# A change to a kernel

A Trainium2 kernel in raw Bass for eight cores. Each change is traced through the code before it is run; then its result is given, and at the end why.

## The inputs

The reference program's inputs, by name, type and shape, before any split over the cores:

~~~text
L0_attn_hidden_states: float32 [4, 2048, 2048]
L0_attn_Wq: float32 [2048, 2048]
L0_attn_bq: float32 [2048]
L0_attn_Wk: float32 [512, 2048]
L0_attn_bk: float32 [512]
L0_attn_Wv: float32 [512, 2048]
L0_attn_bv: float32 [512]
L0_attn_Wo: float32 [2048, 2048]
L0_ffn_down_w: float32 [2048, 1024]
L0_ffn_down_b: float32 [1024]
L0_ffn_up_w: float32 [1024, 2048]
L0_ffn_up_b: float32 [2048]
L0_ffn_router_w: float32 [2048, 8]
L0_ffn_router_b: float32 [8]
L0_ffn_shared_w1: float32 [1024, 1024]
L0_ffn_shared_b1: float32 [1024]
L0_ffn_shared_w2: float32 [1024, 1024]
L0_ffn_shared_b2: float32 [1024]
L0_ffn_core_w: float32 [2048, 2048]
L0_ffn_core_b: float32 [2048]
L0_ffn_e0_w1: float32 [1024, 1024]
L0_ffn_e0_b1: float32 [1024]
L0_ffn_e0_w2: float32 [1024, 1024]
L0_ffn_e0_b2: float32 [1024]
L0_ffn_e1_w1: float32 [1024, 2048]
L0_ffn_e1_b1: float32 [2048]
L0_ffn_e1_w2: float32 [2048, 1024]
L0_ffn_e1_b2: float32 [1024]
L0_ffn_e2_w1: float32 [1024, 3072]
L0_ffn_e2_b1: float32 [3072]
L0_ffn_e2_w2: float32 [3072, 1024]
L0_ffn_e2_b2: float32 [1024]
L0_ffn_e3_w1: float32 [1024, 4096]
L0_ffn_e3_b1: float32 [4096]
L0_ffn_e3_w2: float32 [4096, 1024]
L0_ffn_e3_b2: float32 [1024]
L0_ffn_e4_w1: float32 [1024, 1024]
L0_ffn_e4_b1: float32 [1024]
L0_ffn_e4_w2: float32 [1024, 1024]
L0_ffn_e4_b2: float32 [1024]
L0_ffn_e5_w1: float32 [1024, 2048]
L0_ffn_e5_b1: float32 [2048]
L0_ffn_e5_w2: float32 [2048, 1024]
L0_ffn_e5_b2: float32 [1024]
L0_ffn_e6_w1: float32 [1024, 3072]
L0_ffn_e6_b1: float32 [3072]
L0_ffn_e6_w2: float32 [3072, 1024]
L0_ffn_e6_b2: float32 [1024]
L0_ffn_e7_w1: float32 [1024, 4096]
L0_ffn_e7_b1: float32 [4096]
L0_ffn_e7_w2: float32 [4096, 1024]
L0_ffn_e7_b2: float32 [1024]
~~~

## The kernel

This version passes the check below.

~~~python
import numpy as np
import ml_dtypes
import concourse.bass as bass
import concourse.mybir as mybir
from concourse.bass_utils import run_bass_kernel_spmd
F32 = mybir.dt.float32
BF16 = mybir.dt.bfloat16
I32 = mybir.dt.int32
AF = mybir.ActivationFunctionType
ALU = mybir.AluOpType
AX = mybir.AxisListType
HID = 2048
T = 1024
L = 1024
NE = 8
HE = [1024, 2048, 3072, 4096, 1024, 2048, 3072, 4096]
NCH = [h // 128 for h in HE]
CH_BASE = np.cumsum([0] + NCH).tolist()
NCH_TOT = sum(NCH)
EPS_ATTN = 1e-6
EPS_LN = 1e-5
CAP = [448, 320, 256, 192, 448, 320, 256, 192]
STRIDE = 1032
GROUPS = [(e, g) for e in range(NE) for g in range(HE[e] // 1024)]
NG = len(GROUPS)
WQ0, WO0, DN0, SW1, CO0 = 2, 6, 10, 12, 13
EX0 = 17
SW2 = EX0 + 2 * NG
UP0 = SW2 + 1
NBLK = UP0 + 2
class Count:
    def __init__(self, handle):
        self.h = handle
        self.v = 0
class Lane:
    def __init__(self, count):
        self.count = count
        self.q = []
        self.seen = {}
    def after(self, *toks):
        for tok in toks:
            if tok is None:
                continue
            c, val = tok
            if self.seen.get(id(c), 0) >= val:
                continue
            self.seen[id(c)] = val
            self.q.append(lambda eng, h=c.h, val=val: eng.wait_ge(h, val))
    def do(self, fn, *toks):
        self.after(*toks)
        self.q.append(fn)
    def step(self, fn, *toks):
        self.after(*toks)
        c = self.count
        c.v += 1
        self.q.append(lambda eng, h=c.h: fn(eng).then_inc(h, 1))
        return (c, c.v)
    def dma(self, c, out, in_, *toks):
        self.after(*toks)
        c.v += 16
        self.q.append(lambda eng, h=c.h: eng.dma_start(out, in_).then_inc(h, 16))
        return (c, c.v)
    def branch(self, count):
        kept = (self.q, self.seen, self.count)
        self.q, self.seen, self.count = [], dict(self.seen), count
        return kept
    def join(self, kept, flag):
        body = self.q
        self.q, self.seen, self.count = kept
        def run_if(eng):
            reg = eng.value_load(flag)
            with eng.If(reg > 0):
                for it in body:
                    it(eng)
        self.q.append(run_if)
    def run(self, eng):
        for it in self.q:
            it(eng)
def build_nc():
    C = CAP
    nc = bass.Bass("TRN2", target_bir_lowering=False,
                   detect_race_conditions=False)
    def din(name, shape, dt=F32):
        return nc.dram_tensor(name, list(shape), dt, kind="ExternalInput")
    wts = din("wts", (NBLK, 4, 128, 2048))
    x4 = din("x4", (4, 4, 128, 2048))
    bq_t = din("bq_t", (128, 16))
    bk_b = din("bk_b", (128, 512))
    bv_b = din("bv_b", (128, 512))
    down_b_t = din("down_b_t", (128, 8))
    up_b_t = din("up_b_t", (128, 16))
    core_b_t = din("core_b_t", (128, 16))
    b1_t = din("b1_t", (128, NCH_TOT + 8))
    b2all = din("b2all", (9, L))
    rw32 = din("rw32", (128, 512))
    rb_b = din("rb_b", (128, 64))
    cst_f = din("cst_f", (128, 488))
    cst_h = din("cst_h", (128, 384), BF16)
    sel_h = din("sel_h", (48, 2048), BF16)
    out = nc.dram_tensor("out", [HID, T], F32, kind="ExternalOutput")
    xg = nc.dram_tensor("xg", [NE * STRIDE, L], BF16, kind="Internal")
    yd = nc.dram_tensor("yd", [NE * STRIDE, L], F32, kind="Internal")
    import contextlib
    stx = contextlib.ExitStack()
    def sb(name, shape, dt):
        return stx.enter_context(nc.sbuf_tensor(name, list(shape), dt))
    def cnt(name):
        return Count(stx.enter_context(nc.semaphore(name)))
    bank = [stx.enter_context(nc.psum_tensor(f"bk{i}", [128, 512], F32))
            for i in range(8)]
    bankh = [b.bitcast(BF16) for b in bank]
    rA = sb("rA", (128, 16384), F32)
    rB = sb("rB", (128, 8192), F32)
    rC = sb("rC", (128, 8192), F32)
    rD = sb("rD", (128, 4096), F32)
    rE = sb("rE", (128, 4096), F32)
    rS = sb("rS", (128, 4096), F32)
    ms = sb("ms", (128, 6144), F32)
    smx = sb("smx", (128, 528), F32)
    def hv(t):
        return t[:].bitcast(BF16)
    slot = {
        "A0": hv(rA)[:, 0:8192], "A1": hv(rA)[:, 8192:16384],
        "A2": hv(rA)[:, 16384:24576], "A3": hv(rA)[:, 24576:32768],
        "B0": hv(rB)[:, 0:8192], "B1": hv(rB)[:, 8192:16384],
        "C0": hv(rC)[:, 0:8192], "C1": hv(rC)[:, 8192:16384],
        "D": hv(rD), "E": hv(rE), "S": hv(rS),
    }
    cin = {k: [cnt(f"c{k}_{q}") for q in range(4)] for k in slot}
    bqs = sb("bqs", (128, 16), F32)
    dbs = sb("dbs", (128, 8), F32)
    ubs = sb("ubs", (128, 16), F32)
    cbs = sb("cbs", (128, 16), F32)
    bsum = sb("bsum", (128, 16), F32)
    b1s = sb("b1s", (128, NCH_TOT + 8), F32)
    rbb = sb("rbb", (128, 64), F32)
    cf = sb("cf", (128, 488), F32)
    ch = sb("ch", (128, 384), BF16)
    epsc = sb("epsc", (128, 1), F32)
    wc = sb("wc", (128, 256), BF16)
    gat = sb("gat", (128, 16), F32)
    slt = sb("slt", (128, 16), I32)
    flg = sb("flg", (128, 1), I32)
    matf = cf[:, 0:128]
    selr = cf[:, 128:136]
    w8c = cf[:, 136:200]
    nct = cf[:, 200:264]
    sbase = cf[:, 264:336]
    capc = cf[:, 336:344]
    wct = cf[:, 344:472]
    idb = ch[:, 0:128]
    trib = ch[:, 128:256]
    oneb = ch[:, 256:384]
    kvaug = hv(smx)[:, 0:520]
    ksel = hv(smx)[:, 520:776]
    rws = smx[:, 0:512]
    def msl(a, n=512):
        return ms[:, a:a + n]
    cPE, cAC, cDV, cPO = cnt("cPE"), cnt("cAC"), cnt("cDV"), cnt("cPO")
    c_ld = cnt("c_ld")
    c_zf = cnt("c_zf")
    c_sel = cnt("c_sel")
    c_rw = cnt("c_rw")
    c_xr = [cnt(f"c_xr{i}") for i in range(4)]
    c_sc = cnt("c_sc")
    c_lx = [cnt(f"c_lx{i}") for i in range(4)]
    c_ys = [cnt(f"c_ys{i}") for i in range(4)]
    c_ga = [cnt(f"c_ga{i}") for i in range(2)]
    c_rr = cnt("c_rr")
    c_out = cnt("c_out")
    pe, ac, dv, po, sp = Lane(cPE), Lane(cAC), Lane(cDV), Lane(cPO), Lane(None)
    def load(name, blk, *free):
        po.after(*free)
        return [po.dma(cin[name][q], slot[name][:, q * 2048:(q + 1) * 2048],
                       wts.ap()[blk, q]) for q in range(4)]
    bfree = [None] * 8
    def mm(o, lt, r, a, z, skip=False):
        return lambda e: e.matmul(o, lt, r, start=a, stop=z,
                                  skip_group_check=skip)
    def tp(o, i, idn):
        return lambda e: e.transpose(o, i, idn)
    def act(o, i, f, bias=None, scale=None):
        kw = {}
        if bias is not None:
            kw["bias"] = bias
        if scale is not None:
            kw["scale"] = scale
        return lambda e: e.activation(o, i, f, **kw)
    def tt(o, a, b, op):
        return lambda e: e.tensor_tensor(o, a, b, op)
    def ts(o, a, s1, s2, o1, o2=None):
        if o2 is None:
            return lambda e: e.tensor_scalar(o, a, s1, None, o1)
        return lambda e: e.tensor_scalar(o, a, s1, s2, o1, o2)
    def stt(o, a, s, b, o1, o2):
        return lambda e: e.scalar_tensor_tensor(o, a, s, b, o1, o2)
    def cp(o, i):
        return lambda e: e.tensor_copy(o, i)
    def mset(o, val):
        return lambda e: e.memset(o, val)
    wk, xb, wv = [], [[], [], [], []], []
    for q in range(4):
        cs = slice(q * 2048, (q + 1) * 2048)
        wk.append(po.dma(cin["D"][q], slot["D"][:, cs], wts.ap()[0, q]))
        xb[2].append(po.dma(cin["A2"][q], slot["A2"][:, cs], x4.ap()[2, q]))
        wv.append(po.dma(cin["E"][q], slot["E"][:, cs], wts.ap()[1, q]))
    for b in (3, 0, 1):
        for q in range(4):
            cs = slice(q * 2048, (q + 1) * 2048)
            xb[b].append(po.dma(cin[f"A{b}"][q], slot[f"A{b}"][:, cs],
                                x4.ap()[b, q]))
    bkb, bvb = msl(0), msl(512)
    for s_, d_ in [(bk_b, bkb), (bv_b, bvb), (bq_t, bqs[:]), (down_b_t, dbs[:]),
                   (up_b_t, ubs[:]), (core_b_t, cbs[:]), (b1_t, b1s[:]),
                   (rb_b, rbb[:]), (cst_f, cf[:]), (cst_h, ch[:])]:
        t_ld = sp.dma(c_ld, d_, s_.ap())
    sel = ms[0:48, 4096:5120].bitcast(BF16)
    t_sel = sp.dma(c_sel, sel, sel_h.ap())
    zy = rC[:, 0:1024]
    zt = hv(rC)[:, 0:1024]
    dv.do(mset(epsc[:, 0:1], EPS_LN))
    t_zm = dv.step(mset(zy, 0.0))
    for e in range(NE):
        for r0 in range(0, C[e], 128):
            t_zf = sp.dma(c_zf, xg.ap()[e * STRIDE + r0:e * STRIDE + r0 + 128, :],
                          zt, t_zm)
    skr = [hv(rB)[:, i * 512:(i + 1) * 512] for i in range(8)]
    vr = [hv(rB)[:, 4096 + i * 520:4096 + (i + 1) * 520] for i in range(8)]
    ones4d = hv(rB)[:, 4096:4096 + 8 * 520].rearrange(
        "p (s g c) -> p s g c", g=4, c=130)[:, :, :, 128:130]
    t_one = dv.step(mset(ones4d, 1.0))
    t1 = [msl(1024), msl(1536)]
    t2 = [msl(2048), msl(2560)]
    t3 = [msl(3072), msl(3584)]
    t_sk = [None] * 16
    t_kv = [None] * 16
    t3_tok = [None, None]
    t2_tok = [None, None]
    def kv_evict(s, kb, vb, tk, tv):
        i = s % 2
        ring_free = t_kv[s - 8] if s >= 8 else None
        dv.after(t_ld)
        a = dv.step(tt(t1[i], bank[kb][:], bkb, ALU.add), tk)
        bfree[kb] = a
        m = dv.step(ts(t2[i], t1[i], 0.0, None, ALU.min), a, t2_tok[i])
        x = ac.step(act(t3[i], t2[i], AF.Exp), m, t3_tok[i])
        t2_tok[i] = x
        vd = vr[s % 8].rearrange("p (g c) -> p g c", c=130)[:, :, 0:128]
        v = dv.step(tt(vd, bank[vb][:].rearrange("p (g c) -> p g c", c=128),
                       bvb.rearrange("p (g c) -> p g c", c=128), ALU.add),
                    tv, ring_free, t_one)
        bfree[vb] = v
        t_sk[s] = dv.step(stt(skr[s % 8], t1[i], 0.0, t3[i], ALU.max, ALU.add),
                          x)
        t3_tok[i] = t_sk[s]
    def kv_state(s):
        pe.after(t_sk[s])
        if s == 0:
            pe.after(bfree[6], bfree[7])
        for g in range(4):
            f = mm(bank[6 + g // 2][:, (g % 2) * 130:(g % 2) * 130 + 129],
                   skr[s % 8][:, g * 128:(g + 1) * 128],
                   vr[s % 8][:, g * 130:g * 130 + 129],
                   s == 0 and g % 2 == 0, s == 15, True)
            if g == 3:
                t_kv[s] = pe.step(f)
            else:
                pe.do(f)
    xs = lambda b, jc, s: slot[f"A{b}"][:, jc * 512 + s * 128:
                                        jc * 512 + s * 128 + 128]
    wkc = lambda jc: slot["D"][:, jc * 512:(jc + 1) * 512]
    wvc = lambda jc: slot["E"][:, jc * 512:(jc + 1) * 512]
    tks, tvs = [None] * 4, [None] * 4
    for q in range(4):
        for wsl, wt, b0, tt_ in ((wkc, wk, 0, tks), (wvc, wv, 4, tvs)):
            pe.after(wt[q], xb[2][q])
            for s in range(4):
                for jc in range(4 * q, 4 * q + 4):
                    f = mm(bank[b0 + s][:], xs(2, jc, s), wsl(jc),
                           jc == 0, jc == 15)
                    if jc == 15:
                        tt_[s] = pe.step(f)
                    else:
                        pe.do(f)
    t_x2done = tvs[3]
    for s in range(4):
        kv_evict(s, s, 4 + s, tks[s], tvs[s])
    kv_next = 0
    t_x3done = None
    for n, b in enumerate((3, 0, 1)):
        pe.after(*xb[b])
        for s4 in range(4):
            s = 4 + 4 * n + s4
            kb = 2 * (s % 3)
            toks = []
            for wsl, bi in ((wkc, kb), (wvc, kb + 1)):
                pe.after(bfree[bi])
                for jc in range(16):
                    f = mm(bank[bi][:], xs(b, jc, s4), wsl(jc), jc == 0, jc == 15)
                    if jc == 15:
                        toks.append(pe.step(f))
                    else:
                        pe.do(f)
            kv_evict(s, kb, kb + 1, toks[0], toks[1])
            while kv_next <= s - 3:
                kv_state(kv_next)
                kv_next += 1
            if s == 7:
                t_x3done = toks[1]
    t_kvw = toks[1]
    sp.after(t_x2done)
    for e in range(NE):
        for r0 in range(C[e], STRIDE, 128):
            m = min(128, STRIDE - r0)
            t_zf = sp.dma(c_zf, yd.ap()[e * STRIDE + r0:e * STRIDE + r0 + m, :],
                          zy[0:m, :])
    QS = ["S", "A2", "A3", "C1"]
    wq = [None] * 4
    wq[0] = load("S", WQ0)
    wq[3] = load("C1", WQ0 + 3)
    wq[1] = load("A2", WQ0 + 1, t_x2done)
    wq[2] = load("A3", WQ0 + 2, t_x3done)
    OS = ["D", "E", "S", "B0"]
    wo = [None] * 4
    wo[0] = load("D", WO0, t_kvw)
    wo[1] = load("E", WO0 + 1, t_kvw)
    sq = lambda th, h: slot[f"B{th}"][:, h * 512:(h + 1) * 512]
    at = lambda th, h: slot[f"C{th}"][:, h * 512:(h + 1) * 512]
    rdn = [ms[0:48, 5120:5376].bitcast(BF16), ms[0:48, 5376:5632].bitcast(BF16)]
    rcp = ms[0:16, 5632:6144]
    bcs = [msl(0), msl(512)]
    dv.do(mset(ms[0:48, 5120:5632], 0.0))
    t_sq = [[None] * 16, [None] * 16]
    t_rd = [None, None]
    t_bcs = [None, None]
    t_ksel = None
    def kv_finish():
        for g in range(4):
            c = dv.step(cp(kvaug[:, g * 130:g * 130 + 129],
                           bank[6 + g // 2][:, (g % 2) * 130:(g % 2) * 130 + 129]),
                        t_kv[15])
        z = dv.step(mset(ksel, 0.0))
        bfree[6] = bfree[7] = c
        dv.after(z, c)
        for h in range(16):
            g = h // 4
            k = dv.step(cp(ksel[:, 17 * h:17 * h + 1],
                           kvaug[:, g * 130 + 128:g * 130 + 129]))
        return k
    def den_mm(th, h):
        pe.after(t_sq[th][h], t_ksel)
        if h == 0:
            pe.after(bfree[6 + th])
        f = mm(bank[6 + th][0:16, :], ksel[:, h * 16:h * 16 + 16], sq(th, h),
               h == 0, h == 15)
        return pe.step(f)
    def rden(th, tok):
        a = dv.step(ts(rcp, bank[6 + th][0:16, :], EPS_ATTN, None, ALU.add), tok)
        bfree[6 + th] = a
        b = dv.step(lambda e: e.reciprocal(rcp, rcp), a)
        c = dv.step(cp(rdn[th][0:16, :], rcp), b)
        t_rd[th] = dv.step(tt(rdn[th][32:48, :], rcp, rdn[th][0:16, :],
                              ALU.subtract), c)
    def attn_head(th, h):
        b = pe.step(mm(bank[5][:], sel[:, h * 128:(h + 1) * 128], rdn[th],
                       True, True), t_rd[th], t_sel, bfree[5])
        n = pe.step(mm(bank[4][:], kvaug[:, (h // 4) * 130:(h // 4) * 130 + 128],
                       sq(th, h), True, True), bfree[4])
        c = ac.step(act(bcs[h % 2], bank[5][:], AF.Copy), b, t_bcs[h % 2])
        bfree[5] = c
        t = dv.step(tt(at(th, h), bank[4][:], bcs[h % 2], ALU.mult), n, c, t_zf,
                    q_last[3])
        bfree[4] = t_bcs[h % 2] = t
        return n, t
    t_at = [[None] * 16, [None] * 16]
    t1_tok = [None, None]
    q_last = [None] * 4
    nq = 0
    for th in range(2):
        for f_ in range(16):
            bi = nq % 3
            i = nq % 2
            blk = f_ // 4
            pe.after(bfree[bi], wq[blk][f_ % 4], *xb[th])
            for jc in range(16):
                f = mm(bank[bi][:],
                       slot[QS[blk]][:, (f_ % 4) * 2048 + jc * 128:
                                     (f_ % 4) * 2048 + jc * 128 + 128],
                       slot[f"A{th}"][:, jc * 512:(jc + 1) * 512],
                       jc == 0, jc == 15)
                if jc == 15:
                    tq = pe.step(f)
                else:
                    pe.do(f)
            if th == 1 and f_ % 4 == 3:
                q_last[blk] = tq
            if th == 0 and f_ == 0:
                while kv_next < 16:
                    kv_state(kv_next)
                    kv_next += 1
                t_ksel = kv_finish()
            r = ac.step(act(t1[i], bank[bi][:], AF.Relu, bias=bqs[:, f_:f_ + 1]),
                        tq, t1_tok[i], t3_tok[i])
            m = dv.step(ts(t2[i], bank[bi][:], bqs[:, f_:f_ + 1], 0.0, ALU.add,
                           ALU.min), r, t2_tok[i])
            bfree[bi] = m
            x = ac.step(act(t3[i], t2[i], AF.Exp), m, t3_tok[i])
            t2_tok[i] = x
            ring_free = t_kv[15]
            t_sq[th][f_] = dv.step(tt(sq(th, f_), t1[i], t3[i], ALU.add), x,
                                   ring_free)
            t1_tok[i] = t3_tok[i] = t_sq[th][f_]
            nq += 1
            if f_ >= 2:
                td = den_mm(th, f_ - 2)
            if th == 1 and f_ >= 1:
                t_at[0][f_ - 1] = attn_head(0, f_ - 1)
        if th == 0:
            pend = [14, 15]
            for h in pend:
                td = den_mm(0, h)
            rden(0, td)
    t_at[0][15] = attn_head(0, 15)
    for h in (14, 15):
        td = den_mm(1, h)
    rden(1, td)
    t_qdone = tq
    wo[2] = load("S", WO0 + 2, q_last[0])
    wo[3] = load("B0", WO0 + 3, t_at[0][15][0], t_kv[15])
    y1 = lambda th, oc: rA[:, th * 8192 + oc * 512:th * 8192 + oc * 512 + 512]
    x2b = lambda th, oc: slot[f"B{1 - th}"][:, oc * 512:(oc + 1) * 512]
    gx2 = lambda th, oc: slot[f"C{th}"][:, oc * 512:(oc + 1) * 512]
    xr = [[rA[:, 12288 + i * 512:12288 + (i + 1) * 512] for i in range(4)],
          [msl(1024 + i * 512) for i in range(4)]]
    S1 = [rA[:, 14336:14848], msl(4096)]
    S2 = [rA[:, 14848:15360], msl(4608)]
    sqt = [msl(3072), msl(3584)]
    mean, rstd = msl(0), msl(512)
    tmp = [msl(5120), msl(5632)]
    t_sqt = [t3_tok[0], t3_tok[1]]
    t_xr = [None] * 4
    t_stat = [None, None]
    t_x2 = [[None] * 16, [None] * 16]
    t_x2b = [[None] * 16, [None] * 16]
    t_gx2 = [[None] * 16, [None] * 16]
    t_tmp = [None, None]
    t_mr = None
    wo_done = [[None] * 4, [None] * 4]
    def ln_stats(s1, s2, toks, after_mean):
        a = pe.step(mm(bank[6][:], matf, s1, True, True), bfree[6], *toks)
        b = pe.step(mm(bank[7][:], matf, s2, True, True), bfree[7])
        c = dv.step(cp(mean, bank[6][:]), a, after_mean)
        d = dv.step(tt(rstd, mean, mean, ALU.mult), c)
        e = dv.step(tt(rstd, bank[7][:], rstd, ALU.subtract), b, d)
        bfree[6], bfree[7] = c, e
        f = ac.step(act(rstd, rstd, AF.Sqrt, bias=epsc[:, 0:1]), e)
        return dv.step(lambda en: en.reciprocal(rstd, rstd), f), b
    def ln1_tile(th, oc):
        i = oc % 2
        a = dv.step(tt(tmp[i], y1(th, oc), mean, ALU.subtract), t_stat[th],
                    t_tmp[i])
        b = dv.step(tt(y1(th, oc), tmp[i], rstd, ALU.mult), a)
        t_tmp[i] = b
        t_x2[th][oc] = b
        t_x2b[th][oc] = ac.step(act(x2b(th, oc), y1(th, oc), AF.Copy), b,
                                wo_done[1][3] if th == 1 else t_at[1][15][0])
        t_gx2[th][oc] = ac.step(act(gx2(th, oc), y1(th, oc), AF.Gelu),
                                wo_done[th][3])
    nw = 0
    ys2 = [None, None]
    for th in range(2):
        for oc in range(16):
            bi = nw % 3
            blk = oc // 4
            i = oc % 2
            rb = oc % 4
            xtok = sp.dma(c_xr[rb], xr[th][rb],
                          x4.ap()[th, oc // 4, :, (oc % 4) * 512:(oc % 4) * 512 + 512],
                          t_xr[rb], q_last[2] if th == 0 else None,
                          t1_tok[0], t1_tok[1], t2_tok[0], t2_tok[1])
            pe.after(bfree[bi], wo[blk][oc % 4])
            for fc in range(16):
                if oc == 0:
                    pe.after(t_at[th][fc][1])
                f = mm(bank[bi][:],
                       slot[OS[blk]][:, (oc % 4) * 2048 + fc * 128:
                                     (oc % 4) * 2048 + fc * 128 + 128],
                       at(th, fc), fc == 0, fc == 15)
                if fc == 15:
                    tw = pe.step(f)
                else:
                    pe.do(f)
            if oc % 4 == 3:
                wo_done[th][blk] = tw
            ty = dv.step(tt(y1(th, oc), bank[bi][:], xr[th][rb], ALU.add), tw, xtok)
            bfree[bi] = t_xr[rb] = ty
            tq2 = ac.step(act(sqt[i], y1(th, oc), AF.Square), ty, t_sqt[i])
            if oc == 0:
                q0 = tq2
            elif oc == 1:
                s1t = dv.step(tt(S1[th], y1(th, 0), y1(th, 1), ALU.add), ty)
                s2t = dv.step(tt(S2[th], sqt[0], sqt[1], ALU.add), q0, tq2)
                t_sqt = [s2t, s2t]
            else:
                s1t = dv.step(tt(S1[th], S1[th], y1(th, oc), ALU.add), ty, s1t)
                s2t = dv.step(tt(S2[th], S2[th], sqt[i], ALU.add), tq2, s2t)
                t_sqt[i] = s2t
            nw += 1
            if th == 0:
                t_at[1][oc] = attn_head(1, oc)
            elif oc == 0:
                t_stat[0], _ = ln_stats(S1[0], S2[0], ys2[0], t_at[1][15][1])
            else:
                ln1_tile(0, oc - 1)
        ys2[th] = (s1t, s2t)
    ln1_tile(0, 15)
    dn = [load("D", DN0, wo_done[1][0]), load("E", DN0 + 1, wo_done[1][1])]
    t_rw = sp.dma(c_rw, rws, rw32.ap(), t_at[1][15][0])
    lgt = [msl(1024), msl(1536)]
    t_lg = [None, None]
    t_lgm = [None] * 8
    def router(th):
        pe.after(bfree[5], t_rw)
        for jc in range(16):
            q = jc % 4
            f = mm(bank[5][32 * q:32 * q + 32, :], rws[:, jc * 32:(jc + 1) * 32],
                   y1(th, jc), jc < 4, jc >= 12)
            pe.after(t_x2[th][jc])
            tr = pe.step(f)
        t_lg[th] = dv.step(cp(lgt[th], bank[5][:]), tr)
        bfree[5] = t_lg[th]
    def logits(th):
        if th == 0:
            pe.after(bfree[4])
        for k in range(4):
            ti = 4 * th + k
            t_lgm[ti] = pe.step(mm(bank[4][:, ti * 8:(ti + 1) * 8],
                                   lgt[th][:, k * 128:(k + 1) * 128], selr,
                                   ti == 0, ti == 7, True), t_lg[th])
    gT = lambda th, lc: slot["S"][:, th * 4096 + lc * 512:
                                  th * 4096 + (lc + 1) * 512]
    t_gT = [[None] * 8, [None] * 8]
    dn_last = [None, None]
    nd = 0
    def down_tile(th, lc):
        nonlocal nd
        bi = nd % 3
        blk = lc // 4
        pe.after(bfree[bi], dn[blk][lc % 4])
        for jc in range(16):
            pe.after(t_x2b[th][jc])
            f = mm(bank[bi][:],
                   slot["DE"[blk]][:, (lc % 4) * 2048 + jc * 128:
                                   (lc % 4) * 2048 + jc * 128 + 128],
                   x2b(th, jc), jc == 0, jc == 15)
            if jc == 15:
                td = pe.step(f)
            else:
                pe.do(f)
        dn_last[blk] = td
        t_gT[th][lc] = ac.step(act(gT(th, lc), bank[bi][:], AF.Gelu,
                                   bias=dbs[:, lc:lc + 1]), td,
                               wo_done[1][2])
        bfree[bi] = t_gT[th][lc]
        nd += 1
        return td
    grow = lambda ti: hv(ms)[:, ti * 1024:(ti + 1) * 1024]
    t_gr = [None] * 8
    def grow_tile(ti):
        th, k = ti // 4, ti % 4
        bi = 6 + ti % 2
        pe.after(bfree[bi])
        for lc in range(8):
            t = pe.step(tp(bankh[bi][:, lc * 128:(lc + 1) * 128],
                           gT(th, lc)[:, k * 128:(k + 1) * 128], idb),
                        t_gT[th][lc])
        t_gr[ti] = dv.step(cp(grow(ti), bankh[bi][:]), t, t_lgm[7],
                           t_tmp[0], t_tmp[1])
        bfree[bi] = t_gr[ti]
    router(0)
    for lc in range(2):
        down_tile(0, lc)
    t_stat[1], _ = ln_stats(S1[1], S2[1], ys2[1], t_tmp[1])
    for oc in range(16):
        ln1_tile(1, oc)
    logits(0)
    for lc in range(2, 8):
        t_d0 = down_tile(0, lc)
    router(1)
    sw1 = load("B1", SW1, t_d0)
    down_tile(1, 4)
    logits(1)
    for lc in (5, 6, 7):
        down_tile(1, lc)
    co = [None] * 4
    co[0] = load("E", CO0, dn_last[1])
    def r3(a):
        return a.rearrange("p (t e) -> p t e", e=8)
    def rt(i):
        return ms[:, 5120 + i * 64:5184 + i * 64]
    def bc(a):
        return a.unsqueeze(2).to_broadcast((128, 8, 8))
    lg, e1, mk1, lg2, mk2, wk_, pr, Mf = [rt(i) for i in range(8)]
    sl = ms[:, 5632:5704]
    m1 = ms[:, 5704:5712]
    m2 = ms[:, 5712:5720]
    mx = ms[:, 5720:5728]
    sm = ms[:, 5728:5736]
    p1 = ms[:, 5736:5744]
    t_e = ms[:, 5744:5752]
    sf = ms[:, 5752:5768]
    ov = ms[:, 5768:5776]
    ovm = ms[:, 5776:5777]
    M9 = ms[:, 5780:5816].bitcast(BF16)
    cM = ms[:, 5816:5852].bitcast(BF16)
    cMf = ms[:, 5860:5932]
    def d1(fn, *toks):
        nonlocal t_r
        t_r = dv.step(fn, t_r, *toks)
        return t_r
    t_r = None
    def red(o, a, op):
        return lambda e: e.tensor_reduce(o, r3(a), AX.X, op)
    def routing():
        nonlocal t_r
        d1(tt(lg, bank[4][:, 0:64], rbb[:], ALU.add), t_lgm[7], t_tmp[0], t_tmp[1])
        bfree[4] = t_r
        d1(tt(lg, lg, nct, ALU.add))
        d1(red(m1, lg, ALU.max))
        d1(tt(r3(e1), r3(lg), bc(m1), ALU.is_ge))
        d1(tt(wk_, e1, w8c, ALU.mult))
        d1(red(mx, wk_, ALU.max))
        d1(tt(r3(mk1), r3(wk_), bc(mx), ALU.is_equal))
        d1(stt(lg2, mk1, -1e30, lg, ALU.mult, ALU.add))
        d1(red(m2, lg2, ALU.max))
        d1(tt(r3(e1), r3(lg2), bc(m2), ALU.is_ge))
        d1(tt(wk_, e1, w8c, ALU.mult))
        d1(red(mx, wk_, ALU.max))
        d1(tt(r3(mk2), r3(wk_), bc(mx), ALU.is_equal))
        d1(tt(r3(pr), r3(lg), bc(m1), ALU.subtract))
        x = ac.step(act(pr, pr, AF.Exp), t_r)
        a = dv.step(tt(t_e, m2, m1, ALU.subtract))
        x2 = ac.step(act(t_e, t_e, AF.Exp), a)
        d1(tt(Mf, mk1, mk2, ALU.add))
        d1(mset(cMf, 0.0))
        for t in range(1, 9):
            d1(tt(cMf[:, t * 8:t * 8 + 8], cMf[:, t * 8 - 8:t * 8],
                  Mf[:, t * 8 - 8:t * 8], ALU.add))
        d1(cp(cM, cMf))
        d1(mset(M9, 0.0))
        tm = d1(cp(M9[:, 0:64], Mf))
        pe.do(mm(bank[3][:, 0:72], oneb, cM, True, False), tm, bfree[3])
        tr = pe.step(mm(bank[3][:, 0:72], trib, M9, False, True))
        d1(red(sm, pr, ALU.add), x)
        d1(lambda e: e.reciprocal(sm, sm))
        d1(tt(p1, t_e, sm, ALU.mult), x2)
        d1(tt(p1, p1, sm, ALU.subtract))
        x3 = ac.step(act(t_e, p1, AF.Exp), t_r)
        d1(tt(sl, bank[3][:, 0:72], sbase, ALU.add), tr)
        d1(tt(ov, bank[3][:, 64:72], capc, ALU.subtract))
        bfree[3] = t_r
        d1(tt(wk_, mk1, sl[:, 0:64], ALU.mult))
        d1(red(sf[:, 0:8], wk_, ALU.add))
        d1(tt(wk_, mk2, sl[:, 0:64], ALU.mult))
        d1(red(sf[:, 8:16], wk_, ALU.add))
        t_sl = d1(cp(slt[:], sf))
        d1(lambda e: e.tensor_reduce(ovm, ov, AX.X, ALU.max))
        d1(ts(ovm, ovm, 0.0, None, ALU.max))
        t_fl = d1(cp(flg[:], ovm))
        d1(ts(sm, t_e, 1.0, None, ALU.add), x3)
        d1(lambda e: e.reciprocal(sm, sm))
        g0 = gat[:, 0:8]
        g1 = gat[:, 8:16]
        d1(ts(g0, sm, 10.0, None, ALU.mult))
        d1(tt(g1, g0, t_e, ALU.mult))
        d1(tt(r3(e1), r3(mk1), bc(g0), ALU.mult))
        d1(tt(r3(wk_), r3(mk2), bc(g1), ALU.mult))
        d1(tt(e1, e1, wk_, ALU.add))
        wc3 = wc[:].rearrange("p (t k) -> p t k", k=32)
        d1(cp(wc3[:, :, 8:24], wct.rearrange("p (t k) -> p t k", k=16)))
        t_wc = d1(ts(wc3[:, :, 0:8], r3(e1), -1.0, 10.0, ALU.mult, ALU.add))
        return t_sl, t_fl, t_wc
    for ti in range(4):
        grow_tile(ti)
    t_sl, t_fl, t_wc = routing()
    for lc in range(4):
        t_d1 = down_tile(1, lc)
    co[1] = load("D", CO0 + 1, dn_last[0])
    Us = lambda th, hc: slot["B0"][:, th * 4096 + hc * 512:
                                   th * 4096 + (hc + 1) * 512]
    t_Us = [[None] * 8, [None] * 8]
    nsh = 0
    for hc in range(8):
        for th in range(2):
            bi = nsh % 3
            pe.after(bfree[bi], sw1[hc // 2])
            for lc in range(8):
                f = mm(bank[bi][:],
                       slot["B1"][:, (hc // 2) * 2048 + lc * 256 + (hc % 2) * 128:
                                  (hc // 2) * 2048 + lc * 256 + (hc % 2) * 128 + 128],
                       gT(th, lc), lc == 0, lc == 7)
                pe.after(t_gT[th][lc])
                if lc == 7:
                    tz = pe.step(f)
                else:
                    pe.do(f)
            t_Us[th][hc] = ac.step(act(Us(th, hc), bank[bi][:], AF.Gelu,
                                       bias=b1s[:, NCH_TOT + hc:NCH_TOT + hc + 1]),
                                   tz, t_d1)
            bfree[bi] = t_Us[th][hc]
            nsh += 1
        if hc in (1, 3, 5, 7):
            grow_tile(4 + hc // 2)
    t_sh1 = tz
    for ti in range(8):
        for k in range(2):
            po.after(t_gr[ti], t_sl, t_zf)
            c_sc.v += 16
            def scat(e, ti=ti, k=k):
                return e.indirect_dma_start(
                    xg.ap(), bass.IndirectOffsetOnAxis(
                        ap=slt[:, k * 8 + ti:k * 8 + ti + 1], axis=0),
                    grow(ti), None).then_inc(c_sc.h, 16)
            po.do(scat)
    t_sc = (c_sc, c_sc.v)
    CS = ["E", "D", "B1", "E"]
    co[2] = load("B1", CO0 + 2, t_sh1)
    t_yc = [[None] * 16, [None] * 16]
    co_last = [None] * 4
    nco = 0
    for oc in range(16):
        blk = oc // 4
        for th in range(2):
            bi = nco % 3
            pe.after(bfree[bi], co[blk][oc % 4])
            for jc in range(16):
                pe.after(t_gx2[th][jc])
                f = mm(bank[bi][:],
                       slot[CS[blk]][:, (oc % 4) * 2048 + jc * 128:
                                     (oc % 4) * 2048 + jc * 128 + 128],
                       gx2(th, jc), jc == 0, jc == 15)
                if jc == 15:
                    tc = pe.step(f)
                else:
                    pe.do(f)
            t_yc[th][oc] = dv.step(tt(y1(th, oc), y1(th, oc), bank[bi][:],
                                      ALU.add), tc, t_x2b[th][oc], t_gx2[th][oc])
            bfree[bi] = t_yc[th][oc]
            nco += 1
        if oc % 4 == 3:
            co_last[blk] = tc
        if oc == 3:
            co[3] = load("E", CO0 + 3, co_last[0])
    RING = ["B1", "E", "C0", "C1"]
    ring_free = [co_last[2], co_last[3], co_last[3], co_last[3]]
    order = [(0, 0)]
    for g in range(1, NG):
        order += [(g, 0), (g - 1, 1)]
    order.append((NG - 1, 1))
    wex = {}
    npos = 0
    def next_load(blk):
        nonlocal npos
        s = npos % 4
        npos += 1
        return s, load(RING[s], blk, ring_free[s])
    landing = [hv(ms)[:, 8192 + i * 1024:8192 + (i + 1) * 1024] for i in range(4)]
    Yacc = [msl(i * 1024, 1024) for i in range(4)]
    XgT = lambda b, lc, n: slot["S"][:, b * 4096 + lc * 512:b * 4096 + lc * 512 + n]
    Ub = lambda b, hc, a, n: slot["D"][:, b * 4096 + hc * 512 + a:
                                       b * 4096 + hc * 512 + a + n]
    def tiles(e):
        return [(r0, min(128, C[e] - r0)) for r0 in range(0, C[e], 128)]
    nland = 0
    t_land = [t_r, t_r, t_r, t_r]
    land_of = {}
    def xg_load(e):
        nonlocal nland
        for r0, m in tiles(e):
            i = nland % 4
            nland += 1
            tok = sp.dma(c_lx[i], landing[i][0:m, :],
                         xg.ap()[e * STRIDE + r0:e * STRIDE + r0 + m, :],
                         t_sc, t_land[i])
            land_of[(e, r0)] = (i, tok)
            t_land[i] = None
            xg_tr_plan.setdefault(e, []).append((r0, m, i, tok))
    xg_tr_plan = {}
    xgt_free = [t_sh1, t_sh1]
    t_xgt = {}
    ntr = 0
    def xg_transpose(e, last_gr):
        nonlocal ntr
        b = e % 2
        toks = []
        for r0, m, i, tok in xg_tr_plan[e]:
            bi = 6 + ntr % 2
            ntr += 1
            pe.after(bfree[bi], tok)
            for lc in range(8):
                t = pe.step(tp(bankh[bi][:, lc * 128:lc * 128 + m],
                               landing[i][0:m, lc * 128:(lc + 1) * 128],
                               idb[0:m, 0:m]))
            t_land[i] = t
            dst = slot["S"][:, b * 4096:(b + 1) * 4096].rearrange(
                "p (l n) -> p l n", n=512)[:, :, r0:r0 + m]
            src = bankh[bi].rearrange("p (l n) -> p l n", n=128)[:, :, 0:m]
            c = dv.step(cp(dst, src), t, xgt_free[b], *last_gr)
            bfree[bi] = c
            toks.append(c)
        t_xgt[e] = toks
    u_free = [co_last[1], co_last[1]]
    t_U = {}
    nz = 0
    nm = 0
    def gemm1(gi):
        nonlocal nz
        e, g = GROUPS[gi]
        s, ck = wex[(gi, 0)]
        for hc in range(8):
            bi = nz % 3
            nz += 1
            pe.after(bfree[bi], ck[hc // 2], *t_xgt[e])
            for lc in range(8):
                a = (hc // 2) * 2048 + lc * 256 + (hc % 2) * 128
                f = mm(bank[bi][:, 0:C[e]], slot[RING[s]][:, a:a + 128],
                       XgT(e % 2, lc, C[e]), lc == 0, lc == 7)
                if lc == 7:
                    tz = pe.step(f)
                else:
                    pe.do(f)
            col = CH_BASE[e] + g * 8 + hc
            t_U[(gi, hc)] = ac.step(act(Ub(gi % 2, hc, 0, C[e]),
                                        bank[bi][:, 0:C[e]], AF.Gelu,
                                        bias=b1s[:, col:col + 1]),
                                    tz, u_free[gi % 2])
            bfree[bi] = t_U[(gi, hc)]
        ring_free[s] = tz
        if g == HE[e] // 1024 - 1:
            xgt_free[e % 2] = tz
    t_ydma = [t_sc, t_sc, t_sc, t_sc]
    ytile = {}
    ny = 0
    t_y = {}
    def gemm2(gi):
        nonlocal nm, ny
        e, g = GROUPS[gi]
        last = g == HE[e] // 1024 - 1
        s, ck = wex[(gi, 1)]
        if g == 0:
            for r0, m in tiles(e):
                ytile[(e, r0)] = ny % 4
                ny += 1
        for lh in range(2):
            for r0, m in tiles(e):
                bi = 3 + nm % 3
                nm += 1
                yb = ytile[(e, r0)]
                pe.after(bfree[bi], ck[2 * lh], ck[2 * lh + 1])
                for hc in range(8):
                    a = (2 * lh + hc // 4) * 2048 + (hc % 4) * 512
                    pe.after(t_U[(gi, hc)])
                    f = mm(bank[bi][0:m, :], Ub(gi % 2, hc, r0, m),
                           slot[RING[s]][:, a:a + 512], hc == 0, hc == 7)
                    if hc == 7:
                        tm = pe.step(f)
                    else:
                        pe.do(f)
                dst = Yacc[yb][0:m, lh * 512:(lh + 1) * 512]
                if g == 0:
                    t = dv.step(cp(dst, bank[bi][0:m, :]), tm, t_ydma[yb])
                else:
                    t = dv.step(tt(dst, dst, bank[bi][0:m, :], ALU.add), tm,
                                t_y[(yb, lh)])
                bfree[bi] = t
                t_y[(yb, lh)] = t
        ring_free[s] = tm
        u_free[gi % 2] = tm
        return last
    def y_store(e):
        for r0, m in tiles(e):
            yb = ytile[(e, r0)]
            t_ydma[yb] = sp.dma(c_ys[yb],
                                yd.ap()[e * STRIDE + r0:e * STRIDE + r0 + m, :],
                                Yacc[yb][0:m, :], t_y[(yb, 0)], t_y[(yb, 1)])
    xg_load(0)
    xg_transpose(0, ())
    xg_load(1)
    for idx, (gi, kind) in enumerate(order):
        blk = EX0 + 2 * gi + kind
        wex[(gi, kind)] = next_load(blk)
        e, g = GROUPS[gi]
        ng = HE[e] // 1024
        if kind == 0:
            gemm1(gi)
            if g == ng - 1 and e + 1 < NE:
                xg_transpose(e + 1, ())
                if e + 2 < NE:
                    xg_load(e + 2)
        else:
            if gemm2(gi):
                y_store(e)
    t_lastmm = u_free[(NG - 1) % 2]
    sw2s, sw2 = next_load(SW2)
    up0s, up0 = next_load(UP0)
    up1s, up1 = next_load(UP0 + 1)
    t_yall = list(t_ydma)
    fPE, fAC, fDV = cnt("fPE"), cnt("fAC"), cnt("fDV")
    f_w = [cnt(f"f_w{q}") for q in range(4)]
    f_x = [cnt(f"f_x{i}") for i in range(4)]
    f_y = [cnt(f"f_y{i}") for i in range(4)]
    for ln in (pe, ac, dv, po, sp):
        ln.after(t_fl, t_zf)
    kept = [ln.branch(c) for ln, c in ((pe, fPE), (ac, fAC), (dv, fDV),
                                       (po, None), (sp, None))]
    def beyond():
        fb = list(bfree)
        w_free = t_lastmm
        xt_free = None
        uf = None
        yf = list(t_yall)
        lf = list(t_land)
        nzz = 0
        def fload(blk):
            po.after(w_free)
            return [po.dma(f_w[q], slot["C1"][:, q * 2048:(q + 1) * 2048],
                           wts.ap()[blk, q]) for q in range(4)]
        for e in range(NE):
            for c0 in range(C[e], STRIDE, 512):
                n = min(512, STRIDE - c0)
                tl = [(r, min(128, n - r)) for r in range(0, n, 128)]
                xt = []
                for i, (r, m) in enumerate(tl):
                    row = e * STRIDE + c0 + r
                    tok = sp.dma(f_x[i], landing[i][0:m, :],
                                 xg.ap()[row:row + m, :], lf[i])
                    bi = 6 + i % 2
                    pe.after(fb[bi], tok)
                    for lc in range(8):
                        t = pe.step(tp(bankh[bi][:, lc * 128:lc * 128 + m],
                                       landing[i][0:m, lc * 128:(lc + 1) * 128],
                                       idb[0:m, 0:m]))
                    lf[i] = t
                    dst = slot["S"][:, 0:4096].rearrange(
                        "p (l n) -> p l n", n=512)[:, :, r:r + m]
                    src = bankh[bi].rearrange("p (l n) -> p l n", n=128)[:, :, 0:m]
                    fb[bi] = dv.step(cp(dst, src), t, xt_free, t_lastmm)
                    xt.append(fb[bi])
                ya = {}
                for g in range(HE[e] // 1024):
                    gi = GROUPS.index((e, g))
                    ck = fload(EX0 + 2 * gi)
                    us = []
                    for hc in range(8):
                        bi = nzz % 3
                        nzz += 1
                        pe.after(fb[bi], ck[hc // 2], *xt)
                        for lc in range(8):
                            a = (hc // 2) * 2048 + lc * 256 + (hc % 2) * 128
                            f = mm(bank[bi][:, 0:n], slot["C1"][:, a:a + 128],
                                   XgT(0, lc, n), lc == 0, lc == 7)
                            if lc == 7:
                                w_free = pe.step(f)
                            else:
                                pe.do(f)
                        col = CH_BASE[e] + g * 8 + hc
                        u = ac.step(act(Ub(0, hc, 0, n), bank[bi][:, 0:n], AF.Gelu,
                                        bias=b1s[:, col:col + 1]), w_free, uf,
                                    t_lastmm)
                        fb[bi] = u
                        us.append(u)
                    xt_free = w_free
                    ck = fload(EX0 + 2 * gi + 1)
                    for lh in range(2):
                        for i, (r, m) in enumerate(tl):
                            bi = 3 + nzz % 3
                            nzz += 1
                            pe.after(fb[bi], ck[2 * lh], ck[2 * lh + 1], *us)
                            for hc in range(8):
                                a = (2 * lh + hc // 4) * 2048 + (hc % 4) * 512
                                f = mm(bank[bi][0:m, :], Ub(0, hc, r, m),
                                       slot["C1"][:, a:a + 512], hc == 0, hc == 7)
                                if hc == 7:
                                    w_free = pe.step(f)
                                else:
                                    pe.do(f)
                            dst = Yacc[i][0:m, lh * 512:(lh + 1) * 512]
                            if g == 0:
                                t = dv.step(cp(dst, bank[bi][0:m, :]), w_free, yf[i])
                            else:
                                t = dv.step(tt(dst, dst, bank[bi][0:m, :], ALU.add),
                                            w_free, ya[(i, lh)])
                            fb[bi] = t
                            ya[(i, lh)] = t
                    uf = w_free
                for i, (r, m) in enumerate(tl):
                    row = e * STRIDE + c0 + r
                    yf[i] = sp.dma(f_y[i], yd.ap()[row:row + m, :],
                                   Yacc[i][0:m, :], ya[(i, 0)], ya[(i, 1)])
        for ln in (pe, dv, po, ac):
            ln.after(*yf)
            ln.after(*[t for t in fb if t is not None and t[0] in (fDV, fAC)])
    beyond()
    for ln, k in zip((pe, ac, dv, po, sp), kept):
        ln.join(k, flg[0:1, 0:1])
    Rr = slot["C1"][:, 0:1024]
    coef = slot["C1"][0:17, 1024:2048]
    gb = [[rS[:, i * 2048:i * 2048 + 1024], rS[:, i * 2048 + 1024:i * 2048 + 2048]]
          for i in range(2)]
    t_R1 = po.dma(c_rr, Rr[8:17, :], b2all.ap(), t_lastmm)
    phr = yd.ap().rearrange("(e s) l -> e s l", s=STRIDE)[:, 0, :]
    po.after(*t_yall)
    t_R = po.dma(c_rr, Rr[0:8, :], phr)
    pe.after(t_wc, bfree[7])
    for ti in range(8):
        t = pe.step(tp(bankh[7][0:32, ti * 128:(ti + 1) * 128],
                       wc[:, ti * 32:(ti + 1) * 32], idb))
    t_co = dv.step(cp(coef, bankh[7][0:17, :]), t, t_lastmm)
    bfree[7] = t_co
    accb = [hv(ms)[:, 8192 + i * 1024:8192 + (i + 1) * 1024] for i in range(4)]
    t_acc = [None] * 8
    gb_free = [xgt_free[0], xgt_free[0]]
    accb_free = [t_land[i] for i in range(4)]
    def combine(ti):
        b = ti % 2
        po.after(gb_free[b], xgt_free[1], *t_yall)
        for k in range(2):
            c_ga[b].v += 16
            def gath(e, k=k):
                return e.indirect_dma_start(
                    gb[b][k], None, yd.ap(), bass.IndirectOffsetOnAxis(
                        ap=slt[:, k * 8 + ti:k * 8 + ti + 1], axis=0)
                ).then_inc(c_ga[b].h, 16)
            po.do(gath)
        tg = (c_ga[b], c_ga[b].v)
        a = ac.step(act(gb[b][0], gb[b][0], AF.Copy, scale=gat[:, ti:ti + 1]), tg)
        t_acc[ti] = dv.step(stt(accb[ti % 4], gb[b][1], gat[:, 8 + ti:9 + ti],
                                gb[b][0], ALU.mult, ALU.add), a, tg,
                            accb_free[ti % 4])
        gb_free[b] = t_acc[ti]
    moeT = lambda th, lc: slot["D"][:, th * 4096 + lc * 512:
                                    th * 4096 + (lc + 1) * 512]
    t_mo = [[None] * 8, [None] * 8]
    for ti in range(4):
        combine(ti)
    for th in range(2):
        for lc in range(8):
            pe.after(bfree[lc], sw2[lc // 2])
            for hc in range(8):
                a = (lc // 2) * 2048 + hc * 256 + (lc % 2) * 128
                pe.do(mm(bank[lc][:], slot[RING[sw2s]][:, a:a + 128], Us(th, hc),
                         hc == 0, False), t_Us[th][hc])
        pe.after(t_R, t_R1, t_co)
        for lc in range(8):
            pe.do(mm(bank[lc][:], Rr[0:17, lc * 128:(lc + 1) * 128],
                     coef[:, th * 512:(th + 1) * 512], False, False))
        for k in range(4):
            ti = 4 * th + k
            pe.after(t_acc[ti])
            for lc in range(8):
                f = mm(bank[lc][:, k * 128:(k + 1) * 128],
                       accb[k][:, lc * 128:(lc + 1) * 128], idb, False, k == 3)
                if k < 3 and lc < 7:
                    pe.do(f)
                    continue
                t = pe.step(f)
                if lc == 7:
                    accb_free[k] = t
                if k == 3:
                    if lc % 2 == 0:
                        bfree[lc] = ac.step(act(moeT(th, lc), bank[lc][:], AF.Copy,
                                                scale=0.1), t, t_lastmm)
                    else:
                        bfree[lc] = dv.step(ts(moeT(th, lc), bank[lc][:], 0.1, None,
                                               ALU.mult), t, t_lastmm)
                    t_mo[th][lc] = bfree[lc]
        if th == 0:
            for ti in range(4, 8):
                combine(ti)
    t_sh2 = t
    S1 = [msl(0), msl(512)]
    S2 = [msl(1024), msl(1536)]
    sqt = [msl(2048), msl(2560)]
    mean, rstd = msl(3072), msl(3584)
    tmp4 = [rB[:, i * 512:(i + 1) * 512] for i in range(8)]
    t_bs = dv.step(tt(bsum[:], ubs[:], cbs[:], ALU.add))
    t_sqt = [None, None]
    t_tm = [t_sh2] * 8
    ls = [None, None]
    t_stat = [None, None]
    def ln2_tile(th, oc):
        i = (th * 16 + oc) % 8
        a = po.step(tt(tmp4[i], y1(th, oc), mean, ALU.subtract), t_stat[th], t_tm[i])
        b = dv.step(tt(y1(th, oc), tmp4[i], rstd, ALU.mult), a)
        t_tm[i] = b
        sp.dma(c_out, out.ap()[oc * 128:(oc + 1) * 128, th * 512:(th + 1) * 512],
               y1(th, oc), b)
        return b
    ups = [(up0s, up0), (up1s, up1)]
    nu = 0
    dv.after(*t_yall)
    ac.after(*t_yall)
    po.after(*t_yall)
    for th in range(2):
        for oc in range(16):
            bi = nu % 5
            i = oc % 2
            s, ck = ups[oc // 8]
            pe.after(bfree[bi], ck[(oc % 8) // 2])
            for lc in range(8):
                a = ((oc % 8) // 2) * 2048 + lc * 256 + (oc % 2) * 128
                f = mm(bank[bi][:], slot[RING[s]][:, a:a + 128], moeT(th, lc),
                       lc == 0, lc == 7)
                pe.after(t_mo[th][lc])
                if lc == 7:
                    tu = pe.step(f)
                else:
                    pe.do(f)
            ty = dv.step(stt(y1(th, oc), bank[bi][:], bsum[:, oc:oc + 1],
                             y1(th, oc), ALU.add, ALU.add), tu, t_bs, t_yc[th][oc])
            bfree[bi] = ty
            tq2 = ac.step(act(sqt[i], y1(th, oc), AF.Square), ty, t_sqt[i])
            if oc == 0:
                q0 = tq2
            elif oc == 1:
                s1t = dv.step(tt(S1[th], y1(th, 0), y1(th, 1), ALU.add), ty)
                s2t = po.step(tt(S2[th], sqt[0], sqt[1], ALU.add), q0, tq2)
                t_sqt = [s2t, s2t]
            else:
                s1t = dv.step(tt(S1[th], S1[th], y1(th, oc), ALU.add), ty, s1t)
                s2t = po.step(tt(S2[th], S2[th], sqt[i], ALU.add), tq2, s2t)
                t_sqt[i] = s2t
            nu += 1
            if th == 1:
                if oc == 0:
                    t_stat[0], _ = ln_stats(S1[0], S2[0], ls[0], None)
                else:
                    tl_ = ln2_tile(0, oc - 1)
        ls[th] = (s1t, s2t)
    tl_ = ln2_tile(0, 15)
    t_stat[1], _ = ln_stats(S1[1], S2[1], ls[1], tl_)
    for oc in range(16):
        ln2_tile(1, oc)
    sp.after((c_out, c_out.v))
    with nc.Block("all") as blk:
        @blk.tensor
        def _(e):
            pe.run(e)
        @blk.scalar
        def _(e):
            ac.run(e)
        @blk.vector
        def _(e):
            dv.run(e)
        @blk.gpsimd
        def _(e):
            po.run(e)
        @blk.sync
        def _(e):
            sp.run(e)
    stx.close()
    nc.finalize()
    return nc
def _cols(m, k0, k, c0, n, cc):
    a = m[k0:k0 + k, c0:c0 + n].reshape(k // 128, 128, n // cc, cc)
    return a.transpose(2, 1, 0, 3).reshape(4, 128, 2048)
def _stage_weights(inp):
    f = np.ascontiguousarray
    g = lambda n: inp["L0_ffn_" + n]
    w = np.empty((NBLK, 4, 128, 2048), np.float32)
    for i, n in enumerate(("Wk", "Wv")):
        a = inp["L0_attn_" + n].T.reshape(4, 4, 128, 512)
        w[i] = a.transpose(0, 2, 1, 3).reshape(4, 128, 2048)
    wq, wo = inp["L0_attn_Wq"].T, inp["L0_attn_Wo"].T
    for i in range(4):
        w[WQ0 + i] = _cols(wq, 0, 2048, i * 512, 512, 128)
        w[WO0 + i] = _cols(wo, 0, 2048, i * 512, 512, 128)
        w[CO0 + i] = _cols(g("core_w"), 0, 2048, i * 512, 512, 128)
    for i in range(2):
        w[DN0 + i] = _cols(g("down_w"), 0, 2048, i * 512, 512, 128)
        w[UP0 + i] = _cols(g("up_w"), 0, 1024, i * 1024, 1024, 256)
    w[SW1] = _cols(g("shared_w1"), 0, 1024, 0, 1024, 256)
    w[SW2] = _cols(g("shared_w2"), 0, 1024, 0, 1024, 256)
    for i, (e, gr) in enumerate(GROUPS):
        w[EX0 + 2 * i] = _cols(g(f"e{e}_w1"), 0, 1024, gr * 1024, 1024, 256)
        a = g(f"e{e}_w2")[gr * 1024:(gr + 1) * 1024].reshape(2, 4, 128, 2, 512)
        w[EX0 + 2 * i + 1] = a.transpose(3, 0, 2, 1, 4).reshape(4, 128, 2048)
    m = {"wts": w}
    col = lambda a: f(a.reshape(-1, 128).T)
    m["bq_t"] = col(inp["L0_attn_bq"])
    m["bk_b"] = f(np.broadcast_to(inp["L0_attn_bk"], (128, 512)))
    m["bv_b"] = f(np.broadcast_to(inp["L0_attn_bv"], (128, 512)))
    m["down_b_t"] = col(g("down_b"))
    m["up_b_t"] = col(g("up_b"))
    m["core_b_t"] = col(g("core_b"))
    m["b1_t"] = f(np.concatenate([col(g(f"e{e}_b1")) for e in range(NE)]
                                 + [col(g("shared_b1"))], axis=1))
    m["b2all"] = f(np.stack([g(f"e{e}_b2") for e in range(NE)] + [g("shared_b2")]))
    rw = np.zeros((128, 16, 32), np.float32)
    rw[:, :, 0:8] = g("router_w").reshape(16, 128, 8).transpose(1, 0, 2)
    m["rw32"] = rw.reshape(128, 512)
    m["rb_b"] = f(np.broadcast_to(np.tile(g("router_b"), 8), (128, 64)))
    cost = np.array([2 * 1024 * h for h in HE], np.float32) * np.float32(1e-7)
    cf = np.zeros((128, 488), np.float32)
    cf[:, 0:128] = 1.0 / 2048
    for q in range(4):
        for e in range(8):
            cf[32 * q + e, 128 + e] = 1.0
    cf[:, 136:200] = np.tile(8.0 - np.arange(8), 8)
    cf[:, 200:264] = np.tile(-cost, 8)
    cf[:, 264:336] = np.tile(np.arange(8) * STRIDE + 1.0, 9)
    cf[:, 336:344] = np.array(CAP) - 1.0
    cf[:, 344:472] = np.tile(np.r_[np.full(8, 10.0), 1.0, np.zeros(7)], 8)
    m["cst_f"] = cf
    h = np.zeros((128, 384), np.float32)
    h[:, 0:128] = np.eye(128)
    h[:, 128:256] = np.triu(np.ones((128, 128)), 1)
    h[:, 256:384] = 1.0
    m["cst_h"] = h.astype(ml_dtypes.bfloat16)
    s = np.zeros((48, 16, 128), np.float32)
    for i in range(16):
        s[i, i, :] = 1.0
        s[32 + i, i, :] = 1.0
    m["sel_h"] = s.reshape(48, 2048).astype(ml_dtypes.bfloat16)
    return m
def kernel(**inputs):
    x = np.asarray(inputs["L0_attn_hidden_states"], dtype=np.float32)
    wmap = _stage_weights({k: np.asarray(v, dtype=np.float32)
                           for k, v in inputs.items()
                           if k != "L0_attn_hidden_states"})
    nc = build_nc()
    in_maps = []
    for c in range(8):
        b, half = c // 2, c % 2
        xt = x[b].T.reshape(4, 4, 128, 4, 512).transpose(3, 0, 2, 1, 4)
        if half:
            xt = xt[[2, 3, 0, 1]]
        im = dict(wmap)
        im["x4"] = np.ascontiguousarray(xt).reshape(4, 4, 128, 2048)
        in_maps.append(im)
    res = run_bass_kernel_spmd(nc, in_maps, core_ids=list(range(8)))
    y = np.empty((4, 2048, 2048), dtype=np.float32)
    for c in range(8):
        b, half = c // 2, c % 2
        y[b, half * 1024:(half + 1) * 1024, :] = res.results[c]["out"].T
    return y
~~~

## The check

Each version is built for the chip and then run in the instruction-level simulator with its race detector on. The run must end, and the outputs must be finite and agree with the reference within bounds. A version can fail by a data race, a semaphore race, a deadlock, NaN or inf, wrong values, a read of memory that it has not written, or a refusal by the build. The simulator fills memory that was never written with NaN and refuses most reads of bytes that still belong to an earlier tile.

## Change 1, to the kernel above

~~~diff
--- before.py
+++ after.py
@@ -19,7 +19,7 @@
 NCH_TOT = sum(NCH)
 EPS_ATTN = 1e-6
 EPS_LN = 1e-5
-CAP = [448, 320, 256, 192, 448, 320, 256, 192]
+CAP = [384, 256, 192, 128, 320, 256, 192, 128]
 STRIDE = 1032
 GROUPS = [(e, g) for e in range(NE) for g in range(HE[e] // 1024)]
 NG = len(GROUPS)
@@ -314,6 +314,8 @@
             m = min(128, STRIDE - r0)
             t_zf = sp.dma(c_zf, yd.ap()[e * STRIDE + r0:e * STRIDE + r0 + m, :],
                           zy[0:m, :])
+            t_zf = sp.dma(c_zf, xg.ap()[e * STRIDE + r0:e * STRIDE + r0 + m, :],
+                          zt[0:m, :])
     QS = ["S", "A2", "A3", "C1"]
     wq = [None] * 4
     wq[0] = load("S", WQ0)
~~~

### Trace

1. Hunk 1 alters `CAP` from [448,320,256,192]×2 to [384,256,192,128,320,256,192,128]. It changes `tiles(e)`, the matmul width `C[e]`, the start of the `yd` zero fill, `capc`, and the chunks of `beyond()`. Hunk 2 adds, per pass of the `range(C[e], STRIDE, 128)` loop, one SP DMA from `zt` (rC, bf16 columns 0:1024) to `xg` rows C[e] and up, counted on `c_zf`.

2. Landing slots: can fewer tiles break the ring? Tile counts become 3,2,2,1,3,2,2,1. Expert 0 takes slots 0,1,2, expert 1 takes 3,0, expert 2 takes 1,2, expert 3 takes 3, and the last takes 3. Each `xg_load(e + 2)` is issued after `xg_transpose(e + 1)`, which sets `t_land[i] = t`. No slot is reused while its entry is None. Each `c_lx[i]` has one DMA in flight.

3. Yacc ring: expert 0 takes yb 0,1,2, expert 1 takes 3,0. The first copy at g == 0 waits `t_ydma[yb]`, set by `y_store(0)`, which is emitted before `gemm2` of expert 1. Expert 3 holds yb 3 alone through four groups and chains on `t_y[(yb, lh)]`. This closes.

4. Shapes: C[e] is at most 384, inside a 512-column bank. Tiles are 128 or 64 rows, and both pass through `idb[0:m, 0:m]` and `bank[bi][0:m, :]`. These are legal.

5. Overflow: `capc` is CAP−1 and slots start at `sbase` = e·1032+1, so the highest main row is C[e]−1. A larger count sets `flg`, and every lane runs its branch. For C=384 the chunks are 512 and 136 rows (128+8); for C=128 they are 512 and 392 (three tiles of 128 and one of 8). At most four tiles fit landing and Yacc. C1 is free there: 40 expert loads end at slot 3, then SW2, UP0 and UP1 take B1, E and C0. `fload` waits `w_free`, starting at `t_lastmm`. Both `fload` calls, the `xt_free` and `uf` waits, and the final `ln.after(*yf)` keep their order for the new sizes. The rows it reads from `xg` now have zeros or scattered tokens. Whether the data overflows cannot be read here, but the branch holds by this trace.

6. Source lifetime: does anything overwrite `zt` while the added DMAs read it? C0 is first written by `attn_head`, whose DVE step waits `t_zf`. The name is read when called, so it is the final value. First loop: 3+2+2+1+3+2+2+1 = 16 DMAs. Second loop: 6+7+7+8+6+7+7+8 = 56 passes, two DMAs each, 112. The final value is 128·16 = 2048, every increment included. `wq[3]` fills C1, which is outside those bytes. The scatter also waits `t_sl, t_zf`, so no zero can land over a token.

7. Destinations of the zero fills: are the two `xg` fills disjoint? The first loop writes `r0:r0 + 128` without clipping to C[e]. For expert 0, C=384, it covers 0–383 and the new loop starts at 384: disjoint. For expert 2, C=192, r0 is 0 and 128, so rows 0–255 are written, while the added DMA starts at r0=192 and writes 192–319. Rows 192–255 (DRAM rows 2064+192 onward) are written twice. Expert 6 repeats this. Expert 4, C=320, has first-loop rows 0–383 and new rows 320–447, so 320–383 are shared. For the last pass of expert 2, r0=960 and m=72 ends at 1032, so it does not cross into the next expert.

8. Does a wait order each overlapping pair? The earlier DMA waits only `t_zm`. Before the second loop stands `sp.after(t_x2done)`, a PE token depending on `wk`, `xb[2]` and `wv` loads from the Pool queue, none of which wait on `c_zf`. The added DMA has no token. The first reader of `c_zf` is `attn_head`, later and on another engine. Only the shared SP queue connects the pair. The Trainium skill's DMA page says two DMAs through the same engine or queue are not ordered in their writes and that the completion semaphore is the ordering available. Thus two DRAM writes to the same rows can be in flight together.

9. Effect on values: both writes carry zeros, and the scatter waits for both, so the numbers stay correct. The old code wrote `xg` only in the first loop and `yd` only in the second, so no such overlap existed.

10. Weighing: no deadlock, shape or capacity fault was found. The one fault is the unordered write-after-write on `xg` for experts 2, 4 and 6, present whether or not the overflow branch runs. The race detector is expected to report it early, although equal data makes it harmless to the output; a detector that treats one queue as ordered would let it pass.

Verdict before the run: it fails with a data race (chance of passing: 27 in 100).

### Result

The version failed with a data race.

~~~text
RaceCondition: Single-core race (core 0)
WRITE(xg) without proper synchronization with prior op WRITE(xg) that updates c_zf to 112, but this WRITE only waited on c_zf >= 0. Both are SDMA packets (numbered per (queue, engine) ring, over the whole run, in the order their producers registered them): prior is packets on HWDGE queue of SP (qSPDynamicHW) engines 0,1,2,3,4,5,6,7,8,9,10,11,12,13,14,15 (#17 on engine 0); current is packets on HWDGE queue of SP (qSPDynamicHW) engines 0,1,2,3,4,5,6,7,8,9,10,11,12,13,14,15 (#54 on engine 0): the two DMAs spray these bytes over their engines differently (or the simulator does not know which engin [cut]
Prior Instruction I-17148 :  SP DMACopy out=[dt.bfloat16@xg_set+2244608:[[1024, 128], [1, 1024]]] in=[dt.bfloat16@rC_set:[[16384, 128], [1, 1024]]] queue=qSPDynamicHW mode=Copy oob_is_err=True cce_op=AluOpType.bypass single_packet=False ant_dge_precooked=True  update:S[c_zf]+=16
Current Instruction I-17186 :  SP DMACopy out=[dt.bfloat16@xg_set+2310144:[[1024, 128], [1, 1024]]] in=[dt.bfloat16@rC_set:[[16384, 128], [1, 1024]]] queue=qSPDynamicHW mode=Copy oob_is_err=True cce_op=AluOpType.bypass single_packet=False ant_dge_precooked=True  update:S[c_zf]+=16
~~~

## Trying a fix

Step 7 found it: `c_zf` 112 is the seventh fill, expert 2 at r0=128. Offset 2244608 is row 2192, writing 2192–2319; offset 2310144 is row 2256, so 2256–2319 overlap. A repair must clip the first fill at `C[e]`, which also separates experts 4 and 6.

~~~diff
--- before.py
+++ after.py
@@ -223,6 +223,7 @@
     for e in range(NE):
         for r0 in range(0, C[e], 128):
-            t_zf = sp.dma(c_zf, xg.ap()[e * STRIDE + r0:e * STRIDE + r0 + 128, :],
-                          zt, t_zm)
+            m = min(128, C[e] - r0)
+            t_zf = sp.dma(c_zf, xg.ap()[e * STRIDE + r0:e * STRIDE + r0 + m, :],
+                          zt[0:m, :], t_zm)
     skr = [hv(rB)[:, i * 512:(i + 1) * 512] for i in range(8)]
     vr = [hv(rB)[:, 4096 + i * 520:4096 + (i + 1) * 520] for i in range(8)]
~~~

The first loop now ends exactly at `C[e]`, where the added fill starts, so all `xg` fills are disjoint and every row is still zeroed before the scatter. The DMA count stays 128 and the final `c_zf` value 2048; 64-row transfers bring no new wait. The remaining risk is a fault that the early race hid, chiefly in the overflow branch under the smaller capacities. Its waits were retraced and appear to close, so passing is likely. Chance of passing: 85 in 100.

The patched version passed the check.

The run confirms that the clipped fill removes the race and that no second fault shows in the simulator; the patched version was not run on a chip. The patch cures the fault: it adds no wait, keeps all 128 fills and the whole change, and gives up only the doubled zero writes. The same line mends experts 2, 4 and 6. Clipping is not the only repair, though the try says that a repair must clip: with the spill left in, an SP wait for the first loop's total on `c_zf` (16 fills, 256) before the second loop would order the writes too. Whether the overflow branch ran is not shown.

## Why change 1 failed

The rule that decides the case is in the Trainium skill's DMA page: sharing a queue does not order two writes, and nothing orders DMAs across the 16 engines, over which these fills are spread. Before the change the unclipped spill was harmless, because no other zero fill wrote `xg` and the scatter waits for `t_zf`. On a chip (not run) the code shows no harm from the overlap either: both writes carry zeros, and both have landed before any token is written.

The trace in hindsight. The forecast was right. Steps 7 and 8 decided it, and they hold. The result settles step 10's doubt whether the detector would treat the shared SP queue as ordering this pair: it does not. Step 9's view that the values stay right agrees with the code; the failing version's values are not shown, since the race ended its run. Its sentence on the old code holds for the zero fills only: the scatter also writes `xg`, and `y_store` also writes `yd`. The pass of the patched version supports steps 2 to 6 in the simulator, except that whether the overflow branch of step 5 ran is not shown.

To carry over. When a second fill is added that starts where an earlier tiled fill should end, check that the earlier loop clips its last tile for every size, or that the second fill waits for the first; without either, sizes that are not multiples of the tile (here 192 and 320, which the old `CAP` also held) make the two overlap, and a shared DMA queue does not order the writes.
